# Deformable-sampling layers: gather-index staging moved from GpSimd to ScalarE, with the handshakes rewritten

A Trainium2 kernel in raw Bass, reviewed for correctness before it was run.

## The reference

~~~python
import numpy as np
import jax
import jax.numpy as jnp
def _softmax(x, axis=-1):
    return jax.nn.softmax(x, axis=axis)
def _gelu(x):
    return jax.nn.gelu(x, approximate=True)
def _silu(x):
    return jax.nn.silu(x)
def _sigmoid(x):
    return jax.nn.sigmoid(x)
def _layernorm(x, axis=-1, eps=1e-05):
    m = jnp.mean(x, axis=axis, keepdims=True)
    v = jnp.var(x, axis=axis, keepdims=True)
    return (x - m) / jnp.sqrt(v + eps)
def _scatter_add(tgt, idx, src, axis=0):
    return tgt.at[idx].add(src)
def _segment_sum(src, seg, n):
    return jax.ops.segment_sum(src, seg, n)
kernel_name = 'mk_conv_preact_d4_conv_nchw256_r2_007c32'
def setup_inputs(seed: int=0):
    np.random.seed(seed)
    _w = jnp.asarray
    def _rec_inputs():
        import jax
        import jax.numpy as jnp
        _gk = jax.random.key(seed)
        x = -0.0001732 + 1 * jax.random.normal(jax.random.fold_in(_gk, 1), (2, 128, 48, 48), jnp.float32)
        return x
    x = _rec_inputs()
    def _L0_conv_setup():
        import jax, jax.numpy as jnp
        import numpy as np
        K = 3
        PAD = 1
        STRIDE = 1
        DIL = 1
        def _bilinear_gather(feat, y, x):
            B, C, H, W = feat.shape
            feat_flat = feat.reshape(B, C, H * W)
            y0 = jnp.floor(y)
            x0 = jnp.floor(x)
            out = jnp.zeros((B, C) + y.shape[1:], feat.dtype)
            for yi in (y0, y0 + 1.0):
                for xi in (x0, x0 + 1.0):
                    wgt = (1.0 - jnp.abs(y - yi)) * (1.0 - jnp.abs(x - xi))
                    valid = (yi >= 0) & (yi <= H - 1) & (xi >= 0) & (xi <= W - 1)
                    yc = jnp.clip(yi, 0, H - 1).astype(jnp.int32)
                    xc = jnp.clip(xi, 0, W - 1).astype(jnp.int32)
                    idx = (yc * W + xc).reshape(B, 1, -1)
                    g = jnp.take_along_axis(feat_flat, idx, axis=2).reshape(B, C, *y.shape[1:])
                    out = out + g * (wgt * valid)[:, None]
            return out
        key = jax.random.key(seed)
        k1, k2, k3, k4, k5 = jax.random.split(key, 5)
        B, Cin, Cout, H, W = (2, 128, 128, 48, 48)
        x = jax.random.normal(k1, (B, Cin, H, W), jnp.float32)
        pw_w = jax.random.normal(k2, (Cout, Cin), jnp.float32) / np.sqrt(Cin)
        off_w = jax.random.normal(k3, (2 * K * K, Cout), jnp.float32) * 0.01
        off_b = jax.random.normal(k4, (2 * K * K,), jnp.float32) * 0.5
        dw_w = jax.random.normal(k5, (Cout, K, K), jnp.float32) / K
        return {'x': x, 'pw_w': pw_w, 'off_w': off_w, 'off_b': off_b, 'dw_w': dw_w}
    _L0_conv_all = _L0_conv_setup()
    _L0_conv_in = {k: v for k, v in _L0_conv_all.items() if k in ('pw_w', 'off_w', 'off_b', 'dw_w')}
    del _L0_conv_all
    def _L1_conv_setup():
        import jax, jax.numpy as jnp
        import numpy as np
        C = 128
        K = 7
        PAD = (K - 1) // 2
        RED = 4
        EPS = 1e-05
        key = jax.random.key(seed)
        k0, k1, k2 = jax.random.split(key, 3)
        B, H, W = (4, 56, 56)
        x = jax.random.normal(k0, (B, C, H, W), jnp.float32)
        w1 = jax.random.normal(k1, (C // RED, C), jnp.float32) * 0.05
        b1 = jnp.zeros((C // RED,), jnp.float32)
        gamma = jnp.ones((C // RED,), jnp.float32)
        beta = jnp.zeros((C // RED,), jnp.float32)
        w2 = jax.random.normal(k2, (K * K * C, C // RED), jnp.float32) * 0.05
        b2 = jnp.zeros((K * K * C,), jnp.float32)
        return dict(x=x, w1=w1, b1=b1, gamma=gamma, beta=beta, w2=w2, b2=b2)
    _L1_conv_all = _L1_conv_setup()
    _L1_conv_in = {k: v for k, v in _L1_conv_all.items() if k in ('w1', 'b1', 'gamma', 'beta', 'w2', 'b2')}
    del _L1_conv_all
    def _L2_conv_setup():
        import jax, jax.numpy as jnp
        import numpy as np
        KH, KW = (3, 3)
        K = KH * KW
        PAD, STRIDE, DIL = (1, 1, 1)
        def _conv(x, w, b):
            y = jax.lax.conv_general_dilated(x, w, (STRIDE, STRIDE), ((PAD, PAD), (PAD, PAD)), rhs_dilation=(DIL, DIL), dimension_numbers=('NCHW', 'OIHW', 'NCHW'))
            return y + b[None, :, None, None]
        def _bilinear_gather(x, py, px):
            B, C, H, W = x.shape
            y0 = jnp.floor(py)
            x0 = jnp.floor(px)
            wy1 = py - y0
            wx1 = px - x0
            wy0 = 1.0 - wy1
            wx0 = 1.0 - wx1
            xf = x.reshape(B, C, H * W)
            def g(yi, xi):
                valid = (yi >= 0) & (yi < H) & (xi >= 0) & (xi < W)
                yc = jnp.clip(yi, 0, H - 1).astype(jnp.int32)
                xc = jnp.clip(xi, 0, W - 1).astype(jnp.int32)
                idx = (yc * W + xc).reshape(B, -1)
                v = jax.vmap(lambda im, ix: im[:, ix])(xf, idx)
                v = v.reshape(B, C, *yi.shape[1:])
                return v * valid[:, None].astype(x.dtype)
            return (wy0 * wx0)[:, None] * g(y0, x0) + (wy0 * wx1)[:, None] * g(y0, x0 + 1) + (wy1 * wx0)[:, None] * g(y0 + 1, x0) + (wy1 * wx1)[:, None] * g(y0 + 1, x0 + 1)
        key = jax.random.key(seed)
        k1, k2, k3 = jax.random.split(key, 3)
        B, C, H, W = (8, 128, 32, 32)
        x = jax.random.normal(k1, (B, C, H, W), dtype=jnp.float32)
        w_om = jax.random.normal(k2, (3 * K, C, KH, KW), dtype=jnp.float32) * 0.01
        b_om = jnp.zeros((3 * K,), dtype=jnp.float32)
        w_dc = jax.random.normal(k3, (C, C, KH, KW), dtype=jnp.float32) * (1.0 / np.sqrt(C * K))
        b_dc = jnp.zeros((C,), dtype=jnp.float32)
        return {'x': x, 'w_om': w_om, 'b_om': b_om, 'w_dc': w_dc, 'b_dc': b_dc}
    _L2_conv_all = _L2_conv_setup()
    _L2_conv_in = {k: v for k, v in _L2_conv_all.items() if k in ('w_om', 'b_om', 'w_dc', 'b_dc')}
    del _L2_conv_all
    def _L3_conv_setup():
        import jax, jax.numpy as jnp
        import numpy as np
        CHANNEL = 128
        NUM_HEADS = 8
        HEAD_DIM = CHANNEL // NUM_HEADS
        key = jax.random.key(seed)
        k0, k1, k2, k3, k4 = jax.random.split(key, 5)
        s = 1.0 / np.sqrt(CHANNEL)
        return {'x': jax.random.normal(k0, (16, CHANNEL, 32, 32), dtype=jnp.float32), 'Wq': jax.random.uniform(k1, (CHANNEL, CHANNEL), jnp.float32, -s, s), 'Wk': jax.random.uniform(k2, (CHANNEL, CHANNEL), jnp.float32, -s, s), 'Wv': jax.random.uniform(k3, (CHANNEL, CHANNEL), jnp.float32, -s, s), 'Wo': jax.random.uniform(k4, (CHANNEL, CHANNEL), jnp.float32, -s, s)}
    _L3_conv_all = _L3_conv_setup()
    _L3_conv_in = {k: v for k, v in _L3_conv_all.items() if k in ('Wq', 'Wk', 'Wv', 'Wo')}
    del _L3_conv_all
    return {'x': x, 'L0_conv_pw_w': _L0_conv_in['pw_w'], 'L0_conv_off_w': _L0_conv_in['off_w'], 'L0_conv_off_b': _L0_conv_in['off_b'], 'L0_conv_dw_w': _L0_conv_in['dw_w'], 'L1_conv_w1': _L1_conv_in['w1'], 'L1_conv_b1': _L1_conv_in['b1'], 'L1_conv_gamma': _L1_conv_in['gamma'], 'L1_conv_beta': _L1_conv_in['beta'], 'L1_conv_w2': _L1_conv_in['w2'], 'L1_conv_b2': _L1_conv_in['b2'], 'L2_conv_w_om': _L2_conv_in['w_om'], 'L2_conv_b_om': _L2_conv_in['b_om'], 'L2_conv_w_dc': _L2_conv_in['w_dc'], 'L2_conv_b_dc': _L2_conv_in['b_dc'], 'L3_conv_Wq': _L3_conv_in['Wq'], 'L3_conv_Wk': _L3_conv_in['Wk'], 'L3_conv_Wv': _L3_conv_in['Wv'], 'L3_conv_Wo': _L3_conv_in['Wo']}
def reference(x, L0_conv_pw_w, L0_conv_off_w, L0_conv_off_b, L0_conv_dw_w, L1_conv_w1, L1_conv_b1, L1_conv_gamma, L1_conv_beta, L1_conv_w2, L1_conv_b2, L2_conv_w_om, L2_conv_b_om, L2_conv_w_dc, L2_conv_b_dc, L3_conv_Wq, L3_conv_Wk, L3_conv_Wv, L3_conv_Wo):
    import jax
    import jax.numpy as jnp
    def _L0_conv_ref(x, pw_w, off_w, off_b, dw_w):
        import jax, jax.numpy as jnp
        import numpy as np
        K = 3
        PAD = 1
        STRIDE = 1
        DIL = 1
        def _bilinear_gather(feat, y, x):
            B, C, H, W = feat.shape
            feat_flat = feat.reshape(B, C, H * W)
            y0 = jnp.floor(y)
            x0 = jnp.floor(x)
            out = jnp.zeros((B, C) + y.shape[1:], feat.dtype)
            for yi in (y0, y0 + 1.0):
                for xi in (x0, x0 + 1.0):
                    wgt = (1.0 - jnp.abs(y - yi)) * (1.0 - jnp.abs(x - xi))
                    valid = (yi >= 0) & (yi <= H - 1) & (xi >= 0) & (xi <= W - 1)
                    yc = jnp.clip(yi, 0, H - 1).astype(jnp.int32)
                    xc = jnp.clip(xi, 0, W - 1).astype(jnp.int32)
                    idx = (yc * W + xc).reshape(B, 1, -1)
                    g = jnp.take_along_axis(feat_flat, idx, axis=2).reshape(B, C, *y.shape[1:])
                    out = out + g * (wgt * valid)[:, None]
            return out
        B, _, H, W = x.shape
        C = pw_w.shape[0]
        xp = jnp.einsum('bchw,oc->bohw', x, pw_w)
        off = jnp.einsum('bchw,oc->bohw', xp, off_w) + off_b[None, :, None, None]
        off = off.reshape(B, K * K, 2, H, W)
        oy, ox = (off[:, :, 0], off[:, :, 1])
        ky, kx = jnp.meshgrid(jnp.arange(K), jnp.arange(K), indexing='ij')
        ky = ky.reshape(-1).astype(jnp.float32)
        kx = kx.reshape(-1).astype(jnp.float32)
        gh = jnp.arange(H, dtype=jnp.float32) * STRIDE - PAD
        gw = jnp.arange(W, dtype=jnp.float32) * STRIDE - PAD
        base_y = gh[None, :, None] + (ky * DIL)[:, None, None]
        base_x = gw[None, None, :] + (kx * DIL)[:, None, None].transpose(0, 2, 1)
        y = base_y[None] + oy
        xc = base_x[None] + ox
        sampled = _bilinear_gather(xp, y, xc)
        out = jnp.einsum('bckhw,ck->bchw', sampled, dw_w.reshape(C, K * K))
        return out
    def _L1_conv_ref(x, w1, b1, gamma, beta, w2, b2):
        import jax, jax.numpy as jnp
        import numpy as np
        C = 128
        K = 7
        PAD = (K - 1) // 2
        RED = 4
        EPS = 1e-05
        B, Cc, H, W = x.shape
        h = jnp.einsum('oc,bchw->bohw', w1, x) + b1[None, :, None, None]
        mu = h.mean(axis=(0, 2, 3))
        var = h.var(axis=(0, 2, 3))
        h = (h - mu[None, :, None, None]) * jax.lax.rsqrt(var + EPS)[None, :, None, None]
        h = h * gamma[None, :, None, None] + beta[None, :, None, None]
        h = jax.nn.relu(h)
        wgt = jnp.einsum('oc,bchw->bohw', w2, h) + b2[None, :, None, None]
        wgt = wgt.reshape(B, Cc, K, K, H, W)
        xp = jnp.pad(x, ((0, 0), (0, 0), (PAD, PAD), (PAD, PAD)))
        out = jnp.zeros_like(x)
        for i in range(K):
            for j in range(K):
                out = out + wgt[:, :, i, j] * xp[:, :, i:i + H, j:j + W]
        return out
    def _L2_conv_ref(x, w_om, b_om, w_dc, b_dc):
        import jax, jax.numpy as jnp
        import numpy as np
        KH, KW = (3, 3)
        K = KH * KW
        PAD, STRIDE, DIL = (1, 1, 1)
        def _conv(x, w, b):
            y = jax.lax.conv_general_dilated(x, w, (STRIDE, STRIDE), ((PAD, PAD), (PAD, PAD)), rhs_dilation=(DIL, DIL), dimension_numbers=('NCHW', 'OIHW', 'NCHW'))
            return y + b[None, :, None, None]
        def _bilinear_gather(x, py, px):
            B, C, H, W = x.shape
            y0 = jnp.floor(py)
            x0 = jnp.floor(px)
            wy1 = py - y0
            wx1 = px - x0
            wy0 = 1.0 - wy1
            wx0 = 1.0 - wx1
            xf = x.reshape(B, C, H * W)
            def g(yi, xi):
                valid = (yi >= 0) & (yi < H) & (xi >= 0) & (xi < W)
                yc = jnp.clip(yi, 0, H - 1).astype(jnp.int32)
                xc = jnp.clip(xi, 0, W - 1).astype(jnp.int32)
                idx = (yc * W + xc).reshape(B, -1)
                v = jax.vmap(lambda im, ix: im[:, ix])(xf, idx)
                v = v.reshape(B, C, *yi.shape[1:])
                return v * valid[:, None].astype(x.dtype)
            return (wy0 * wx0)[:, None] * g(y0, x0) + (wy0 * wx1)[:, None] * g(y0, x0 + 1) + (wy1 * wx0)[:, None] * g(y0 + 1, x0) + (wy1 * wx1)[:, None] * g(y0 + 1, x0 + 1)
        B, C, H, W = x.shape
        om = _conv(x, w_om, b_om)
        offset = om[:, :2 * K].reshape(B, K, 2, H, W)
        mask = jax.nn.sigmoid(om[:, 2 * K:])
        dy, dx = (offset[:, :, 0], offset[:, :, 1])
        kh = jnp.repeat(jnp.arange(KH), KW)
        kw = jnp.tile(jnp.arange(KW), KH)
        ho = jnp.arange(H)
        wo = jnp.arange(W)
        py = ho[None, None, :, None] * STRIDE - PAD + kh[None, :, None, None] * DIL + dy
        px = wo[None, None, None, :] * STRIDE - PAD + kw[None, :, None, None] * DIL + dx
        sampled = _bilinear_gather(x, py, px)
        sampled = sampled * mask[:, None]
        w = w_dc.reshape(w_dc.shape[0], C, K)
        out = jnp.einsum('bckhw,ock->bohw', sampled, w) + b_dc[None, :, None, None]
        return out
    def _L3_conv_ref(x, Wq, Wk, Wv, Wo):
        import jax, jax.numpy as jnp
        import numpy as np
        CHANNEL = 128
        NUM_HEADS = 8
        HEAD_DIM = CHANNEL // NUM_HEADS
        b, c, h, w = x.shape
        s = h * w
        xt = x.reshape(b, c, s).transpose(0, 2, 1)
        def proj(W):
            y = jnp.einsum('bsc,dc->bsd', xt, W)
            return y.reshape(b, s, NUM_HEADS, HEAD_DIM).transpose(0, 2, 1, 3)
        q, k, v = (proj(Wq), proj(Wk), proj(Wv))
        scale = 1.0 / np.sqrt(HEAD_DIM).astype(np.float32)
        scores = jnp.einsum('bhqd,bhkd->bhqk', q, k) * scale
        attn = jax.nn.softmax(scores, axis=-1)
        out = jnp.einsum('bhqk,bhkd->bhqd', attn, v)
        out = out.transpose(0, 2, 1, 3).reshape(b, s, c)
        z = jnp.einsum('bsc,dc->bsd', out, Wo)
        return z.transpose(0, 2, 1).reshape(b, c, h, w)
    def _gn(v, G=32, eps=1e-05):
        B_, C_, H_, W_ = v.shape
        g = v.reshape(B_, G, C_ // G, H_, W_)
        m = jnp.mean(g, axis=(2, 3, 4), keepdims=True)
        s = jnp.var(g, axis=(2, 3, 4), keepdims=True)
        return ((g - m) / jnp.sqrt(s + eps)).reshape(v.shape)
    def _ln_c(v, eps=1e-06):
        m = jnp.mean(v, axis=1, keepdims=True)
        s = jnp.var(v, axis=1, keepdims=True)
        return (v - m) / jnp.sqrt(s + eps)
    def _ln_t(v, eps=1e-05):
        m = jnp.mean(v, axis=-1, keepdims=True)
        s = jnp.var(v, axis=-1, keepdims=True)
        return (v - m) / jnp.sqrt(s + eps)
    def _to_tokens(v):
        B_, C_, H_, W_ = v.shape
        return v.reshape(B_, C_, H_ * W_).transpose(0, 2, 1)
    def _from_tokens(t, like):
        B_, C_, H_, W_ = like.shape
        return t.transpose(0, 2, 1).reshape(B_, C_, H_, W_)
    x = x + _L0_conv_ref(_gn(x), L0_conv_pw_w, L0_conv_off_w, L0_conv_off_b, L0_conv_dw_w)
    x = x + _L1_conv_ref(_gn(x), L1_conv_w1, L1_conv_b1, L1_conv_gamma, L1_conv_beta, L1_conv_w2, L1_conv_b2)
    x = x + _L2_conv_ref(_gn(x), L2_conv_w_om, L2_conv_b_om, L2_conv_w_dc, L2_conv_b_dc)
    x = x + _L3_conv_ref(_gn(x), L3_conv_Wq, L3_conv_Wk, L3_conv_Wv, L3_conv_Wo)
    return x
_drawn_inputs = setup_inputs
def setup_inputs(seed=0):
    import zlib
    import numpy as np
    out = dict(_drawn_inputs(seed))
    spreads = {'L1_conv_b1': (0.0, 0.8),
     'L1_conv_gamma': (1.0, 0.2),
     'L1_conv_beta': (0.0, 0.1),
     'L1_conv_b2': (0.0, 0.1),
     'L2_conv_b_om': (0.0, 0.1),
     'L2_conv_b_dc': (0.0, 0.1)}
    factors = {'L3_conv_Wq': 8.0, 'L3_conv_Wk': 8.0, 'L3_conv_Wv': 6.014, 'L3_conv_Wo': 5.699}
    for name, (base, spread) in spreads.items():
        noise = np.random.default_rng([zlib.crc32(name.encode()), seed]).standard_normal(out[name].shape)
        drawn = base * np.exp(spread * noise) if base else spread * noise
        out[name] = jnp.asarray(drawn.astype(out[name].dtype))
    for name, factor in factors.items():
        out[name] = (out[name] * factor).astype(out[name].dtype)
    return out
~~~

## The kernel before

This version passed the check below.

Parts that the change does not touch are left out, as marked.

~~~python
from contextlib import ExitStack
import numpy as np
import concourse.bass as bass
from concourse import mybir
F32 = mybir.dt.float32
BF16 = mybir.dt.bfloat16
I32 = mybir.dt.int32
ALU = mybir.AluOpType
ACT = mybir.ActivationFunctionType
AX = mybir.AxisListType
B, C, H, W = 2, 128, 48, 48
S = H * W
N = B * S
GROUP = 4
ROWS = 8
CH = ROWS * W
NCH = S // CH
BANK = 512
K2 = 9
PW = 50
QT = 20
QN = QT * 128
GUARD = 64
TROWS = QN + GUARD
CORNERS = (0, 1, PW, PW + 1)
TILES = S // 128
PARTS = 2
SLOTS = 2
GROUPS = 3
GK = K2 // GROUPS
RO = 32
OT = 3
ROUNDS = NCH // OT
RT = TILES // ROUNDS
K7 = 7
TAPS = K7 * K7
RED = 32
IW = W + K7 - 1
IN = IW * IW
RP = 3 * RED
WQ = 4
HEADS, HD = 8, 16
NH = B * HEADS
KT = S // 128
QC = CH
NQC = S // QC
CHUNKS = NH * NQC
CT = 4
AHEAD = CT + 1
Q_PARTS = (0, 0, 0, 1, 1, 2)
K_PARTS = (0, 1, 2, 0, 1, 0)
KROWS = len(Q_PARTS) * HD
MROWS = 3
ERING = 3
class Chain:
    def __init__(self, eng, sem):
        self.eng, self.sem, self.count, self.base = eng, sem, 0, 0
    def link(self, ins):
        self.count += 1
        ins.then_inc(self.sem, 1)
        self.eng.wait_ge(self.sem, self.base + self.count)
def semaphores(ctx, nc, prefix, names):
    return {n: ctx.enter_context(nc.semaphore(f"{prefix}_{n}")) for n in names.split()}
GN_SEMS = "stats means var std norm gchain "
# ... lines 65 to 80 left out
    chain.link(nc.vector.tensor_copy(t["gm"][:, :, :].rearrange("p b e -> p (b e)"), t["ps"][:, 0, 0:2 * B]))
    chain.link(nc.vector.tensor_tensor(t["msq"][:, :], t["gm"][:, :, 0], t["gm"][:, :, 0], ALU.mult))
    nc.vector.tensor_tensor(t["var"][:, :], t["gm"][:, :, 1], t["msq"][:, :], ALU.subtract).then_inc(s["var"], 1)
    dve.wait_ge(s["std"], 1)
    chain.link(nc.vector.reciprocal(t["rstd"][:, :], t["std"][:, :]))
    for b in range(B):
        write(b, t["gm"][:, b, 0:1], t["rstd"][:, b:b + 1]).then_inc(s["norm"], 1)
def norm_tensor(nc, pe, s, t):
    pe.wait_ge(s["stats"], 1)
    nc.tensor.matmul(t["ps"][:, 0, 0:2 * B], t["gavg"][:, :], t["mv"][:, :, :].rearrange("p b e -> p (b e)"),
                     start=True, stop=True).then_inc(s["means"], 1)
def norm_scalar(nc, act, s, t):
    act.wait_ge(s["var"], 1)
    nc.scalar.activation(t["std"][:, :], t["var"][:, :], ACT.Sqrt, bias=t["eps"][:, 0:1]).then_inc(s["std"], 1)
def window(img, b, r, ky, kx):
    at = (ROWS * r + ky) * PW + kx
    return img[:, b, at:at + ROWS * PW].rearrange("p (r w) -> p r w", w=PW)[:, :, 0:W]
SAMPLE_SEMS = GN_SEMS + ("zeroed pw_mm image off_mm offs tok_mm tok ot_mm mask chain index table0 table1 "
                         "gap gaps copied gather00 gather01 gather02 gather10 gather11 gather12 first_corner weighed summed turned_mm turned out_mm added diag passed")
def sampling_layer(nc, g, modulated):
    TURNS = B * TILES // SLOTS
    with ExitStack() as ctx:
        def sb(name, shape, dt=F32):
            return ctx.enter_context(nc.sbuf_tensor(f"l{2 * modulated}_{name}", shape, dt))
        s = semaphores(ctx, nc, f"l{2 * modulated}", SAMPLE_SEMS)
        t = g
        ps = g["ps"]
        img = sb("img", [128, B, QN])
        offc = sb("offc", [OT * RO, B, ROUNDS, CH])
        tok = sb("tok", [128, B, QT, 128])
        yx = sb("yx", [128, TILES * K2, 2])
        fl = sb("fl", [128, TILES * K2, 2])
        ri = sb("ri", [128, TILES * K2, 2], I32)
        gt = sb("gt", [128, TILES * K2, 2])
        fr = sb("fr", [128, TILES * K2, 2])
        qi = sb("qi", [128, TILES * K2])
        idx = sb("idx", [128, B * TILES * K2], I32)
        wts = sb("wts", [128, B * TILES * K2 * 4])
        idx_s = sb("idx_s", [128, SLOTS, K2], I32)
        wts_s = sb("wts_s", [128, SLOTS, K2 * 4])
        corner = sb("corner", [128, SLOTS, K2, 4 * 128])
        samp = sb("samp", [128, SLOTS, K2, 128])
        turned = sb("turned", [128, SLOTS, K2 * 128])
        if modulated:
            mk = sb("mk", [128, B, TILES * K2])
            wk, offw, offb = g["w_dc"], g["w_om"], g["b_om"]
        else:
            wk = sb("wk", [128, K2, 128])
            offw, offb = g["off_w"], g["off_b"]
            xg = sb("xg", [128, N])
        gap = turned[0:GUARD, 0, 0:4 * 128]
        taps = K2 if modulated else 1
        table = [nc.dram_tensor(f"table{2 * modulated}_{b}", [TROWS, 4 * 128], F32).ap() for b in range(B)]
        gather = [[s[f"gather{slot}{gr}"] for gr in range(GROUPS)] for slot in range(SLOTS)]
        filled = [s["table0"], s["table1"]]
        with nc.Block() as block:
            @block.gpsimd
            def _(pool):
                nc.gpsimd.memset(gap, 0.0).then_inc(s["gap"], 1)
                nc.gpsimd.memset(img[:, :, :], 0.0).then_inc(s["zeroed"], 1)
                def tile(b, i, slot):
                    pool.wait_ge(s["first_corner"], GROUPS * i + GROUPS)
                    pool.sem_inc(s["passed"], 1)
                    nc.gpsimd.tensor_copy(idx_s[:, slot, :], idx[:, bass.ds(i * K2, K2)]).then_inc(s["copied"], 1)
                    pool.wait_ge(s["copied"], i + 1)
                    for gr in range(GROUPS):
                        pool.wait_ge(s["summed"], 3 * GROUPS * i + (3 * gr + 3))
                        pool.sem_inc(s["passed"], 1)
                        for k in range(gr * GK, (gr + 1) * GK):
                            nc.gpsimd.indirect_dma_start(
                                corner[:, slot, k, :], None, table[b],
                                bass.IndirectOffsetOnAxis(ap=idx_s[:, slot, k:k + 1], axis=0),
                            ).then_inc(gather[slot][gr], 16)
                for b in range(B):
                    pool.wait_ge(filled[b], 16 * len(CORNERS) * PARTS)
                    pool.wait_ge(s["index"], b + 1)
                    with pool.Fori(b * TILES // 2, (b + 1) * TILES // 2) as turn:
                        for slot in range(SLOTS):
                            tile(b, turn * SLOTS + slot, slot)
            @block.sync
            def _(sp):
                if not modulated:
                    load_first(sp, g)
                sp.wait_ge(s["gap"], 1)
                for b in range(B):
                    sp.dma_start(table[b][0:GUARD, :], gap).then_inc(s["gaps"], 16)
                    sp.dma_start(table[b][QN:TROWS, :], gap).then_inc(s["gaps"], 16)
                if not modulated:
                    load_rest(sp, g)
                sp.wait_ge(s["gaps"], 16 * 2 * B)
                for b, part in [(b, part) for b in range(B) for part in range(PARTS)]:
                    sp.wait_ge(s["tok"], b * QT // 4 + -(-(part + 1) * QT // (4 * PARTS)))
                    for j, d in enumerate(CORNERS):
                        lo = GUARD - d + part * QN // PARTS
                        sp.dma_start(table[b][lo:lo + QN // PARTS, j * 128:(j + 1) * 128]
                                     .rearrange("(t p) c -> p t c", p=128),
                                     tok[:, b, part * QT // PARTS:(part + 1) * QT // PARTS, :]) \
                            .then_inc(filled[b], 16)
                if not modulated:
                    stack_weights(sp, g)
                for b in range(B):
                    sp.wait_ge(filled[b], 16 * len(CORNERS) * PARTS)
            @block.scalar
            def _(act):
                act.sem_inc(s["turned"], SLOTS)
                act.sem_inc(s["first_corner"], GROUPS * SLOTS)
                if not modulated:
                    act.wait_ge(g["first_loaded"], g["first_total"])
                norm_scalar(nc, act, s, t)
                if modulated:
                    nc.scalar.activation(mk[:, 0, 0:1], g["eps"][:, 0:1], ACT.Sigmoid)
                act.wait_ge(s["zeroed"], 1)
                for b in range(B):
                    if not modulated:
                        for r in range(NCH):
                            n = b * NCH + r
                            act.wait_ge(s["pw_mm"], n + 1)
                            nc.scalar.copy(window(img, b, r, 1, 1),
                                           ps[:, n % 2, 0:CH].rearrange("p (r w) -> p r w", w=W)) \
                                .then_inc(s["image"], 1)
                    for q in range(QT // 4):
                        n = b * (QT // 4) + q
                        act.wait_ge(s["tok_mm"], n + 1)
                        nc.scalar.copy(tok[:, b, 4 * q:4 * q + 4, :].rearrange("p t c -> p (t c)"),
                                       ps[:, 4 + n % 2, :]).then_inc(s["tok"], 1)
                    for rd in range(ROUNDS):
                        n = b * ROUNDS + rd
                        act.wait_ge(s["off_mm"], n + 1)
                        nc.scalar.activation(offc[:, b, rd, :], ps[0:OT * RO, 2 + n % 2, 0:CH],
                                             ACT.Identity, bias=offb[:, 0:1]).then_inc(s["offs"], 1)
                    if modulated:
                        act.wait_ge(s["ot_mm"], b + 1)
                        nc.scalar.activation(
                            mk[:, b, :].rearrange("p (a t k) -> p a t k", a=ROUNDS, k=K2),
                            ps[:, 6:8, 0:RT * RO].rearrange("p a (t r) -> p a t r", r=RO)[:, :, :, 2 * K2:3 * K2],
                            ACT.Sigmoid).then_inc(s["mask"], 1)
                act.wait_ge(s["gaps"], 16 * 2 * B)
                act.wait_ge(s["index"], B)
                def first_corner(turn, slot):
                    i = turn * SLOTS + slot
                    act.wait_ge(s["summed"], 3 * GROUPS * i + 3 * GROUPS)
                    nc.scalar.copy(wts_s[:, slot, :], wts[:, bass.ds(i * K2 * 4, K2 * 4)]).then_inc(s["weighed"], 1)
                    act.wait_ge(s["weighed"], i + 1)
                    act.wait_ge(s["turned_mm"], i + 1)
                    for gr in range(GROUPS):
                        act.wait_ge(gather[slot][gr], turn * (16 * GK) + 16 * GK)
                        for k in range(gr * GK, (gr + 1) * GK):
                            last = nc.scalar.activation(samp[:, slot, k, :], corner[:, slot, k, 0:128],
                                                        ACT.Copy, scale=wts_s[:, slot, 4 * k:4 * k + 1])
                        last.then_inc(s["first_corner"], 1)
                def take_turned(turn, slot):
                    i = turn * SLOTS + slot
                    act.wait_ge(s["turned_mm"], i + (1 + SLOTS))
                    act.wait_ge(s["out_mm"], i + 1)
                    nc.scalar.copy(turned[:, slot, :].rearrange("p (a n) -> p a n", a=3),
                                   ps[:, 3 * slot:3 * slot + 3, 0:CH]).then_inc(s["turned"], 1)
                first_corner(0, 0)
                with act.Fori(0, TURNS - 1) as turn:
                    first_corner(turn, 1)
                    take_turned(turn, 0)
                    first_corner(turn + 1, 0)
                    take_turned(turn, 1)
                first_corner(TURNS - 1, 1)
                take_turned(TURNS - 1, 0)
                take_turned(TURNS - 1, 1)
            @block.vector
            def _(dve):
                dve.sem_inc(s["summed"], 3 * GROUPS * SLOTS)
                dve.sem_inc(s["added"], SLOTS)
                if modulated:
                    def write(b, mean, rstd):
                        dve.wait_ge(s["zeroed"], 1)
                        return nc.vector.tensor_scalar(
                            img[:, b, PW + 1:PW + 1 + H * PW].rearrange("p (r w) -> p r w", w=PW)[:, :, 0:W],
                            g["x"][:, b * S:(b + 1) * S].rearrange("p (r w) -> p r w", w=W),
                            mean, rstd, ALU.subtract, ALU.mult)
                else:
                    def write(b, mean, rstd):
                        return nc.vector.tensor_scalar(xg[:, b * S:(b + 1) * S], g["x"][:, b * S:(b + 1) * S],
                                                       mean, rstd, ALU.subtract, ALU.mult)
                norm_vector(nc, dve, s, t, write, loaded=None if modulated else g["x_loaded"])
                if not modulated:
                    dve.wait_ge(g["first_loaded"], g["first_total"])
                    for k in range(K2):
                        last = nc.vector.tensor_scalar(wk[:, k, :], g["ident"][:, :], g["dw"][:, k:k + 1], None,
                                                       ALU.mult)
                    last.then_inc(s["diag"], 1)
                chain = Chain(dve, s["chain"])
                for b in range(B):
# ... lines 270 to 284 left out
                    if modulated:
                        chain.link(nc.vector.tensor_tensor(gt[:, :, 0], gt[:, :, 0], mk[:, b, :], ALU.mult))
                        chain.link(nc.vector.tensor_tensor(fr[:, :, 0], fr[:, :, 0], mk[:, b, :], ALU.mult))
                    w4 = wts[:, b * TILES * K2 * 4:(b + 1) * TILES * K2 * 4] \
                        .rearrange("p (n j) -> p n j", j=4)
                    for j, (wy, wx) in enumerate(((gt, gt), (gt, fr), (fr, gt), (fr, fr))):
                        nc.vector.tensor_tensor(w4[:, :, j], wy[:, :, 0], wx[:, :, 1], ALU.mult)
                    chain.link(nc.vector.scalar_tensor_tensor(qi[:, :], fl[:, :, 0], float(PW), fl[:, :, 1],
                                                              ALU.mult, ALU.add))
                    last = nc.vector.tensor_scalar(idx[:, b * TILES * K2:(b + 1) * TILES * K2], qi[:, :],
                                                   float(GUARD + PW + 1), None, ALU.add)
                    last.then_inc(s["index"], 1)
                    dve.wait_ge(s["index"], b + 1)
                    if not modulated and b == 0:
                        split_weights(nc, dve, g)
                def sum_corners(turn, slot):
                    i = turn * SLOTS + slot
                    for gr in range(GROUPS):
                        dve.wait_ge(s["first_corner"], GROUPS * i + (GROUPS * SLOTS + gr + 1))
                        for j in range(1, 4):
                            for k in range(gr * GK, (gr + 1) * GK):
                                last = nc.vector.scalar_tensor_tensor(
                                    samp[:, slot, k, :], corner[:, slot, k, j * 128:(j + 1) * 128],
                                    wts_s[:, slot, 4 * k + j:4 * k + j + 1], samp[:, slot, k, :],
                                    ALU.mult, ALU.add)
                            last.then_inc(s["summed"], 1)
                            if j < 3:
                                dve.wait_ge(s["summed"], 3 * GROUPS * i + (3 * GROUPS * SLOTS + 3 * gr + j))
                def add(turn, slot):
                    i = turn * SLOTS + slot
                    dve.wait_ge(s["out_mm"], i + (1 + SLOTS))
                    xt = g["x"][:, bass.ds(i * 128, 128)]
                    if modulated:
                        ins = nc.vector.scalar_tensor_tensor(xt, ps[:, 6 + slot, 0:128], g["b_dc"][:, 0:1], xt,
                                                             ALU.add, ALU.add)
                    else:
                        ins = nc.vector.tensor_tensor(xt, ps[:, 6 + slot, 0:128], xt, ALU.add)
                    ins.then_inc(s["added"], 1)
                    dve.wait_ge(s["added"], i + (1 + SLOTS))
                    nc.vector.bn_stats(g["bst"][:, :, :, :].rearrange("p b t e -> p (b t e)")[:, bass.ds(i * 6, 6)], xt)
                sum_corners(0, 0)
                with dve.Fori(0, TURNS - 1) as turn:
                    sum_corners(turn, 1)
                    add(turn, 0)
                    sum_corners(turn + 1, 0)
                    add(turn, 1)
                sum_corners(TURNS - 1, 1)
                add(TURNS - 1, 0)
                add(TURNS - 1, 1)
            @block.tensor
            def _(pe):
                if not modulated:
                    pe.wait_ge(g["first_loaded"], g["first_total"])
                norm_tensor(nc, pe, s, t)
                for b in range(B):
                    pe.wait_ge(s["norm"], b + 1)
                    if not modulated:
                        for r in range(NCH):
                            n = b * NCH + r
                            if n >= 2:
                                pe.wait_ge(s["image"], n - 1)
                            nc.tensor.matmul(ps[:, n % 2, 0:CH], g["pw"][:, :], xg[:, n * CH:(n + 1) * CH],
                                             start=True, stop=True).then_inc(s["pw_mm"], 1)
                        pe.wait_ge(s["image"], (b + 1) * NCH)
                    for q in range(QT // 4):
# ... lines 350 to 370 left out
                    if b:
                        pe.wait_ge(s["index"], b)
                    for rd in range(ROUNDS):
                        into = ps[:, 6 + rd, 0:RT * RO].rearrange("p (j i r) -> p j i r", j=OT, r=RO)
                        for i in range(CH // 128):
                            last = nc.tensor.matmul(into[:, :, i, :], offc[:, b, rd, i * 128:(i + 1) * 128],
                                                    g["ident"][0:OT * RO, 0:OT * RO], start=True, stop=True)
                    last.then_inc(s["ot_mm"], 1)
                pe.wait_ge(s["tok"], B * QT // 4)
                pe.wait_ge(s["index"], B)
                if not modulated:
                    pe.wait_ge(s["diag"], 1)
                pe.sem_inc(s["turned_mm"], SLOTS)
                pe.sem_inc(s["out_mm"], SLOTS)
                with pe.Fori(0, TURNS) as turn:
                    for slot in range(SLOTS):
                        i = turn * SLOTS + slot
                        pe.wait_ge(s["summed"], 3 * GROUPS * i + 3 * GROUPS * (SLOTS + 1))
                        pe.wait_ge(s["turned"], i + 1)
                        for k in range(K2):
                            last = nc.tensor.transpose(ps[:, 3 * slot + k // 3, (k % 3) * 128:(k % 3 + 1) * 128],
                                                       samp[:, slot, k, :], g["ident"][:, :])
                        last.then_inc(s["turned_mm"], 1)
                        pe.wait_ge(s["turned"], i + 1 + SLOTS)
                        pe.wait_ge(s["added"], i + 1)
                        for k in range(K2):
                            last = nc.tensor.matmul(ps[:, 6 + slot, 0:128], wk[:, k, :],
                                                    turned[:, slot, k * 128:(k + 1) * 128],
                                                    start=(k == 0), stop=(k == K2 - 1))
                        last.then_inc(s["out_mm"], 1)
INV_SEMS = GN_SEMS + ("zeroed ones padded red_mm red rvar rstd rnorm chain relu first rest second prepared "
                      "wgt_mm products dsum psum acc_mm added")
def involution_layer(nc, g):
    with ExitStack() as ctx:
        def sb(name, shape, dt=F32):
            return ctx.enter_context(nc.sbuf_tensor(f"l1_{name}", shape, dt))
# ... lines 407 to 423 left out
        RING = K7
        ACC = 7
        PAIRS = B * NCH // 2
        TP, RW = 2 * TAPS, 2 * K7
        ADDS_READING = {0: 1, 1: 3, 3: 4}
        ADD_AT = 5
        FULL = (((1, 0), (3, 2), (3, 1), (6, 3)), True, (5, 6))
        LESS_POOL = (((1, 0), (3, 2), (3, 1)), True, (3, 5, 6))
        LESS_VECTOR = (((1, 0), (3, 2), (3, 1), (4, 3)), False, (4, 5, 6))
        KINDS = [FULL, FULL, FULL, LESS_VECTOR, FULL, FULL, LESS_POOL]
# ... lines 434 to 443 left out
        with nc.Block() as block:
            @block.gpsimd
            def _(pool):
                nc.gpsimd.memset(pad[:, :, :], 0.0).then_inc(s["zeroed"], 1)
                pool.wait_ge(s["zeroed"], 1)
                nc.gpsimd.memset(mov_a[RP:RP + 1, :], 1.0).then_inc(s["ones"], 1)
                pool.wait_ge(s["ones"], 1)
                nc.gpsimd.memset(mov_b[RP:RP + 2, :], 1.0).then_inc(s["ones"], 1)
                pool.wait_ge(s["ones"], 2)
                for b in range(B):
                    pool.wait_ge(s["norm"], b + 1)
                    nc.gpsimd.tensor_copy(
                        pad[:, b, 3 * IW:3 * IW + H * IW].rearrange("p (r w) -> p r w", w=IW)[:, :, 3:3 + W],
                        xg[:, b * S:(b + 1) * S].rearrange("p (r w) -> p r w", w=W)).then_inc(s["padded"], 1)
                with pool.Fori(0, PAIRS) as pair:
                    for row in range(RW):
                        q = row % 2
                        def add(i, j):
                            nc.gpsimd.tensor_tensor(prod[:, q, i, :], prod[:, q, i, :], prod[:, q, j, :],
                                                    ALU.add).then_inc(s["psum"], 1)
                        done = pair * TP + (row * K7 + RING)
# ... lines 465 to 474 left out
            def _(act):
# ... lines 476 to 483 left out
                def prepare(c, h):
                    at = bass.ds(c * CH, CH)
                    act.wait_ge(s["rest"], c + 1)
                    nc.scalar.activation(relu[:, h, :], red[:, at], ACT.Relu, bias=shift[:, 0:1],
# ... lines 488 to 490 left out
                    act.wait_ge(s["first"], c + 1)
                    nc.scalar.copy(mov_a[0:2 * RED, at], first[0:2 * RED, h, :])
                    nc.scalar.copy(mov_b[0:RED, at], first[0:RED, h, :])
                    act.wait_ge(s["rest"], c + (1 + 2))
                    nc.scalar.copy(mov_b[RED:2 * RED, at], rest[RED:2 * RED, h, :])
                    nc.scalar.copy(mov_a[2 * RED:RP, at], rest[2 * RED:RP, h, :]).then_inc(s["second"], 1)
                for c in range(2):
                    prepare(c, c)
# ... lines 499 to 502 left out
            def _(dve):
                def write(b, mean, rstd):
                    return nc.vector.tensor_scalar(xg[:, b * S:(b + 1) * S], g["x"][:, b * S:(b + 1) * S],
                                                   mean, rstd, ALU.subtract, ALU.mult)
                norm_vector(nc, dve, s, g, write, stats=TILES)
                chain = Chain(dve, s["chain"])
                for n in range(B * NCH):
# ... lines 510 to 517 left out
                nc.vector.tensor_tensor(shift[:, :], g["beta"][:, :], shift[:, :], ALU.subtract).then_inc(s["rnorm"], 1)
                dve.sem_inc(s["rest"], 2)
                def take_rest(c, h):
                    dve.wait_ge(s["first"], c + 1)
# ... lines 522 to 535 left out
                def into_x(c):
                    xt = g["x"][:, bass.ds(c * CH, CH)]
                    nc.vector.tensor_tensor(xt, ps[:, ACC, 0:CH], xt, ALU.add).then_inc(s["added"], 1)
                STEPS = {2: (take_rest, 0), 5: (third_part, 0), 8: (take_rest, 1), 11: (third_part, 1)}
                def rows(pair, b, r2, first=False, last=False):
                    for row in range(RW):
                        half, ky = divmod(row, K7)
# ... lines 543 to 578 left out
            def _(pe):
                norm_tensor(nc, pe, s, g)
                for n in range(B * NCH):
# ... lines 582 to 584 left out
                    nc.tensor.matmul(ps[0:RP, n % 2, 0:CH], g["w1"][:, :], xg[:, n * CH:(n + 1) * CH],
                                     start=True, stop=True).then_inc(s["red_mm"], 1)
                pe.wait_ge(s["red"], B * NCH)
                pe.wait_ge(s["ones"], 2)
                pe.sem_inc(s["acc_mm"], 2)
                def weights(pair, row, kx):
# ... lines 591 to 595 left out
                    nc.tensor.matmul(ps[:, kx, 0:CH], g["wgt_b"][:, k * 128:(k + 1) * 128], mov_b[:, at],
                                     start=False, stop=True).then_inc(s["wgt_mm"], 1)
                def add(pair, row):
                    pe.wait_ge(s["psum"], pair * pool_adds(RW) + pool_adds(row + 1))
                    pe.wait_ge(s["dsum"], pair * vector_adds(RW) + vector_adds(row + 1))
                    pe.wait_ge(s["products"], pair * TP + ((row + 1) * K7 + RING))
                    if row % K7 == 0:
                        pe.wait_ge(s["added"], pair * 2 + (row // K7 + 1))
                    for j in kind(row)[2]:
                        last = nc.tensor.matmul(ps[:, ACC, 0:CH], g["ident"][:, :], prod[:, row % 2, j, :],
# ... lines 606 to 620 left out
ATT_SEMS = GN_SEMS + ("const proj part1 part2 split v_mm v_all stored kmax0 kmax1 key0 key1 query0 query1 query2 "
                      "v_slot st_mm exp av_mm a_mm max negmax nsplit rows_mm rows o_sb ot_mm ochain out z_in "
                      "zt_mm zt z_mm z_added saved pchain passed")
def attention_layer(nc, g, out):
    with ExitStack() as ctx:
        def sb(name, shape, dt=F32):
            return ctx.enter_context(nc.sbuf_tensor(f"l3_{name}", shape, dt))
# ... lines 628 to 648 left out
        stack = nc.dram_tensor("qk_parts", [2 * 3 * B * 128, S], BF16).ap()
        ST, AB, AV, MISC = 0, 3, 6, 7
        RING = 3
# ... lines 652 to 654 left out
        KEY_LOADS = 16 * len(K_PARTS)
        PIECES = [[(0, 0, 0, CT * QC)],
                  [(0, CT * QC, 0, S - CT * QC), (1, 0, S - CT * QC, 2 * CT * QC - S)],
                  [(1, 2 * CT * QC - S, 0, CT * QC)]]
        BATCHES = len(PIECES)
        PAIRS = NH // 2
        UNITS = CT * KT
        V_TILES = N // 128
        ROWS_AT = (1, 6, 10, 15)
        TURN_AT = 3
        Z_AT = {5 + 2 * c: c for c in range(NCH)}
# ... lines 666 to 673 left out
        with nc.Block() as block:
            @block.sync
            def _(sp):
# ... lines 677 to 683 left out
                def keys(n, tile, slot, sem):
                    for i, p in enumerate(K_PARTS):
                        sp.dma_start(tile[HD * i:HD * (i + 1), slot, :],
                                     stack[bass.ds(n * HD + (3 + p) * B * 128, HD), :]).then_inc(sem[slot], 16)
                def queries(m, k):
                    for head, q0, at, n in PIECES[k]:
# ... lines 690 to 721 left out
            def _(pool):
# ... lines 723 to 726 left out
                chain.link(nc.gpsimd.tensor_copy(identb[:, :], g["ident"][:, :]))
                nc.gpsimd.memset(v_s[:, :, :, HD:HD + 1], 1.0).then_inc(s["const"], 1)
                for b in range(B):
                    for side in range(2):
# ... lines 731 to 741 left out
                def split_max(ga, slot):
# ... lines 743 to 748 left out
                    chain.link(nc.gpsimd.tensor_copy(n2, nr[:, slot, :]))
                    nc.gpsimd.tensor_tensor(n3, nr[:, slot, :], n2, ALU.subtract).then_inc(s["nsplit"], 1)
                for ga in range(AHEAD):
                    if ga >= 2:
# ... lines 753 to 778 left out
                for c in range(NCH):
                    if c >= 2:
                        pool.wait_ge(s["zt_mm"], c - 1)
                    gather_heads(nc.gpsimd, c).then_inc(s["z_in"], 1)
            @block.scalar
            def _(act):
# ... lines 785 to 801 left out
                def exp(step, kt, i):
# ... lines 803 to 805 left out
                    nc.scalar.activation(e[:, slot, i, :], ps[:, ST + (kt * CT + i) % RING, 0:QC], ACT.Exp).then_inc(s["exp"], 1)
                def rows(gr, slot, i):
                    act.wait_ge(s["rows_mm"], gr + 1)
                    nc.scalar.copy(qs[KROWS:KROWS + MROWS, slot, i * QC:(i + 1) * QC],
                                   ps[KROWS:KROWS + MROWS, MISC, 0:QC]).then_inc(s["rows"], 1)
# ... lines 811 to 817 left out
                def pair(m, last):
                    for k in range(BATCHES):
# ... lines 820 to 829 left out
                        act.wait_ge(s["ot_mm"], gb + 1)
                        nc.scalar.copy(o_s[:, :], ps[:, AV, 0:QC]).then_inc(s["o_sb"], 1)
                with act.Fori(0, PAIRS - 1) as m:
                    pair(m, False)
                pair(PAIRS - 1, True)
                for c in range(NCH, B * NCH):
                    act.wait_ge(s["zt_mm"], c + 1)
                    act.wait_ge(s["z_mm"], c - 1)
                    nc.scalar.copy(z_t[:, c % 2, :], ps[:, z_banks(c)[0], 0:CH]).then_inc(s["zt"], 1)
            @block.vector
            def _(dve):
# ... lines 841 to 918 left out
            def _(pe):
                norm_tensor(nc, pe, s, g)
                for b in range(B):
                    pe.wait_ge(s["norm"], b + 1)
                    for side in range(2):
                        for r in range(NCH):
# ... lines 925 to 927 left out
                            nc.tensor.matmul(ps[:, n % 2, 0:CH], g["wqk"][:, side, :],
                                             xg[:, b * S + r * CH:b * S + (r + 1) * CH],
                                             start=True, stop=True).then_inc(s["proj"], 1)
                pe.wait_ge(s["part2"], 2 * 2 * B * NCH)
                pe.wait_ge(s["const"], 1)
# ... lines 933 to 941 left out
                def by_query(m, chunk, u):
                    if chunk % CT == 0 and u == 0:
                        turn, slot = divmod(chunk // CT, BATCHES)
                        loads = 16 * len(Q_PARTS) * len(PIECES[slot])
                        pe.wait_ge(query[slot], m * loads + (turn + 1) * loads)
                    if chunk % NQC == 0 and u == 0:
                        pe.wait_ge(kmax[chunk // NQC % 2], m * KEY_LOADS + (chunk // NQC // 2 + 1) * KEY_LOADS)
                    pe.wait_ge(s["max"], m * (2 * NQC * KT) + (chunk * KT + u + 1))
                    q0 = chunk % CT * QC + (u // NQC) * 128
                    nc.tensor.matmul(ps[:, AB + u % RING, 0:CH], qs[0:KROWS, chunk // CT % BATCHES, q0:q0 + 128],
                                     ka[:, chunk // NQC % 2, (u % NQC) * CH:(u % NQC + 1) * CH],
                                     start=True, stop=True).then_inc(s["a_mm"], 1)
                def rows(gr, slot):
                    pe.wait_ge(s["nsplit"], gr + 1)
                    for i in range(3):
                        last = nc.tensor.matmul(ps[KROWS:KROWS + MROWS, MISC, i * 128:(i + 1) * 128],
# ... lines 958 to 965 left out
                def values(n):
                    if n >= 2:
                        pe.wait_ge(s["v_all"], n - 1)
                    nc.tensor.matmul(ps[:, ST + n % 2, 0:128], xg[:, n * 128:(n + 1) * 128], g["wv"][:, :],
                                     start=True, stop=True).then_inc(s["v_mm"], 1)
                for ga in range(AHEAD):
                    for u in range(KT):
# ... lines 973 to 1035 left out
                def project(c):
# ... lines 1037 to 1039 left out
                    nc.tensor.matmul(ps[:, z_banks(c)[1], 0:CH], g["wo"][:, :], z_t[:, c % 2, :],
                                     start=True, stop=True).then_inc(s["z_mm"], 1)
                pe.sem_inc(s["o_sb"], 1)
                pe.sem_inc(s["out"], 1)
# ... lines 1044 to 1054 left out
CONSTS = [
# ... lines 1056 to 1062 left out
FIRST = 7
# ... lines 1064 to 1079 left out
def stack_weights(sp, g):
    sp.wait_ge(g["split"], 8)
    M = TAPS * C // WQ
# ... lines 1083 to 1094 left out
def program(nc, x, consts, out):
    with ExitStack() as ctx:
        g = {name: ctx.enter_context(nc.sbuf_tensor(f"c_{name}", shape, F32)) for name, shape in CONSTS}
        for name, shape in (("bst", [128, B, TILES, 6]), ("mv", [128, B, 2]), ("msq", [128, B]), ("gm", [128, B, 2]),
                            ("var", [128, B]), ("std", [128, B]), ("rstd", [128, B]), ("eps", [128, 1])):
            g[name] = ctx.enter_context(nc.sbuf_tensor(f"n_{name}", shape, F32))
        g["in_x"], g["consts"] = x, consts
        g["x"] = ctx.enter_context(nc.sbuf_tensor("x_map", [128, N], F32))
        g["ps"] = ctx.enter_context(nc.psum_tensor("ps", [128, 8, BANK], F32))
# ... lines 1104 to 1106 left out
        with nc.Block() as block:
            @block.gpsimd
            def _(pool):
                nc.gpsimd.memset(g["eps"][:, :], 1e-5).then_inc(g["first_loaded"], 1)
        with ExitStack() as held:
            for name, rows in (("wgt_a", RP + 1), ("wgt_b", RP + 2)):
                g[name] = held.enter_context(nc.sbuf_tensor(name, [rows, TAPS * C], BF16))
            with ExitStack() as parts:
                g["wp"] = [parts.enter_context(nc.sbuf_tensor(f"wp{i}", [WQ * RED, TAPS * C // WQ], BF16))
                           for i in range(3)]
                g["bp"] = [parts.enter_context(nc.sbuf_tensor(f"bp{i}", [TAPS, C], BF16)) for i in range(3)]
# ... lines 1118 to 1149 left out
def kernel(**inputs):
# ... lines 1151 to 1157 left out
    aps = {k: nc.dram_tensor(f"in_{k}", v.shape, mybir.dt.from_np(v.dtype), kind="ExternalInput").ap()
           for k, v in arrays.items()}
    out = nc.dram_tensor("out", (B, C, S), F32, kind="ExternalOutput").ap()
# ... lines 1161 to 1164 left out
~~~

## The change

The change takes the per-tile copy of gather indices into `idx_s` off the GpSimd queue, so that engine only issues indirect DMAs in the tile loop. ScalarE preloads the indices of the first two tiles once image 0's indices exist. It then stages tile `i + SLOTS` at the end of `first_corner`, when tile `i`'s gathers have landed. The `copied` semaphore now also tells GpSimd that the first-corner reads are done, so the `first_corner` credit of `GROUPS * SLOTS` is dropped, and `idx` gains a zeroed tail for the one staging copy past the last tile.

~~~diff
--- before.py
+++ after.py
@@ -95,9 +95,10 @@
 def window(img, b, r, ky, kx):
     at = (ROWS * r + ky) * PW + kx
     return img[:, b, at:at + ROWS * PW].rearrange("p (r w) -> p r w", w=PW)[:, :, 0:W]
 SAMPLE_SEMS = GN_SEMS + ("zeroed pw_mm image off_mm offs tok_mm tok ot_mm mask chain index table0 table1 "
-                         "gap gaps copied gather00 gather01 gather02 gather10 gather11 gather12 first_corner weighed summed turned_mm turned out_mm added diag passed")
+                         "gap gaps copied gather00 gather01 gather02 gather10 gather11 gather12 first_corner "
+                         "weighed summed turned_mm turned out_mm added diag passed")
 def sampling_layer(nc, g, modulated):
     TURNS = B * TILES // SLOTS
     with ExitStack() as ctx:
         def sb(name, shape, dt=F32):
@@ -113,9 +114,9 @@
         ri = sb("ri", [128, TILES * K2, 2], I32)
         gt = sb("gt", [128, TILES * K2, 2])
         fr = sb("fr", [128, TILES * K2, 2])
         qi = sb("qi", [128, TILES * K2])
-        idx = sb("idx", [128, B * TILES * K2], I32)
+        idx = sb("idx", [128, (B * TILES + SLOTS) * K2], I32)
         wts = sb("wts", [128, B * TILES * K2 * 4])
         idx_s = sb("idx_s", [128, SLOTS, K2], I32)
         wts_s = sb("wts_s", [128, SLOTS, K2 * 4])
         corner = sb("corner", [128, SLOTS, K2, 4 * 128])
@@ -136,13 +137,11 @@
         with nc.Block() as block:
             @block.gpsimd
             def _(pool):
                 nc.gpsimd.memset(gap, 0.0).then_inc(s["gap"], 1)
+                nc.gpsimd.memset(idx[:, B * TILES * K2:], 0)
                 nc.gpsimd.memset(img[:, :, :], 0.0).then_inc(s["zeroed"], 1)
                 def tile(b, i, slot):
-                    pool.wait_ge(s["first_corner"], GROUPS * i + GROUPS)
-                    pool.sem_inc(s["passed"], 1)
-                    nc.gpsimd.tensor_copy(idx_s[:, slot, :], idx[:, bass.ds(i * K2, K2)]).then_inc(s["copied"], 1)
                     pool.wait_ge(s["copied"], i + 1)
                     for gr in range(GROUPS):
                         pool.wait_ge(s["summed"], 3 * GROUPS * i + (3 * gr + 3))
                         pool.sem_inc(s["passed"], 1)
@@ -182,9 +181,10 @@
                     sp.wait_ge(filled[b], 16 * len(CORNERS) * PARTS)
             @block.scalar
             def _(act):
                 act.sem_inc(s["turned"], SLOTS)
-                act.sem_inc(s["first_corner"], GROUPS * SLOTS)
+                def take_indices(i, slot):
+                    nc.scalar.copy(idx_s[:, slot, :], idx[:, bass.ds(i * K2, K2)]).then_inc(s["copied"], 1)
                 if not modulated:
                     act.wait_ge(g["first_loaded"], g["first_total"])
                 norm_scalar(nc, act, s, t)
                 if modulated:
@@ -213,22 +213,28 @@
                         nc.scalar.activation(
                             mk[:, b, :].rearrange("p (a t k) -> p a t k", a=ROUNDS, k=K2),
                             ps[:, 6:8, 0:RT * RO].rearrange("p a (t r) -> p a t r", r=RO)[:, :, :, 2 * K2:3 * K2],
                             ACT.Sigmoid).then_inc(s["mask"], 1)
+                    if b == 0:
+                        act.wait_ge(s["index"], 1)
+                        for slot in range(SLOTS):
+                            take_indices(slot, slot)
                 act.wait_ge(s["gaps"], 16 * 2 * B)
                 act.wait_ge(s["index"], B)
-                def first_corner(turn, slot):
+                def first_corner(turn, slot, last=False):
                     i = turn * SLOTS + slot
                     act.wait_ge(s["summed"], 3 * GROUPS * i + 3 * GROUPS)
                     nc.scalar.copy(wts_s[:, slot, :], wts[:, bass.ds(i * K2 * 4, K2 * 4)]).then_inc(s["weighed"], 1)
                     act.wait_ge(s["weighed"], i + 1)
                     act.wait_ge(s["turned_mm"], i + 1)
                     for gr in range(GROUPS):
                         act.wait_ge(gather[slot][gr], turn * (16 * GK) + 16 * GK)
                         for k in range(gr * GK, (gr + 1) * GK):
-                            last = nc.scalar.activation(samp[:, slot, k, :], corner[:, slot, k, 0:128],
+                            ins = nc.scalar.activation(samp[:, slot, k, :], corner[:, slot, k, 0:128],
                                                         ACT.Copy, scale=wts_s[:, slot, 4 * k:4 * k + 1])
-                        last.then_inc(s["first_corner"], 1)
+                        ins.then_inc(s["first_corner"], 1)
+                    if not last:
+                        take_indices(i + SLOTS, slot)
                 def take_turned(turn, slot):
                     i = turn * SLOTS + slot
                     act.wait_ge(s["turned_mm"], i + (1 + SLOTS))
                     act.wait_ge(s["out_mm"], i + 1)
@@ -239,9 +245,9 @@
                     first_corner(turn, 1)
                     take_turned(turn, 0)
                     first_corner(turn + 1, 0)
                     take_turned(turn, 1)
-                first_corner(TURNS - 1, 1)
+                first_corner(TURNS - 1, 1, last=True)
                 take_turned(TURNS - 1, 0)
                 take_turned(TURNS - 1, 1)
             @block.vector
             def _(dve):
@@ -299,9 +305,9 @@
                         split_weights(nc, dve, g)
                 def sum_corners(turn, slot):
                     i = turn * SLOTS + slot
                     for gr in range(GROUPS):
-                        dve.wait_ge(s["first_corner"], GROUPS * i + (GROUPS * SLOTS + gr + 1))
+                        dve.wait_ge(s["first_corner"], GROUPS * i + (gr + 1))
                         for j in range(1, 4):
                             for k in range(gr * GK, (gr + 1) * GK):
                                 last = nc.vector.scalar_tensor_tensor(
                                     samp[:, slot, k, :], corner[:, slot, k, j * 128:(j + 1) * 128],
~~~

## The check

The check is the build for the chip, then a run in the instruction-level simulator with its race detector on. The run must end, and the outputs must be finite and agree with the reference within bounds. The ways it can end:

A. it passes
B. a data race: two accesses to the same memory (SBUF, PSUM or DRAM) that nothing orders, a PSUM bank conflict among them
C. a semaphore race: a wait that different increments can meet, or an increment or clear that is not ordered with a wait and can change what the wait sees
D. deadlock or hang: instructions wait on each other for ever, whether the build finds the cycle, the simulator stops, or the run times out
E. NaN or inf turns up in an output or on the way
F. wrong values: finite, but they differ from the reference by more than the check allows
G. a read of memory that was never written or still holds another tile's data, or an access out of bounds
H. the build refuses the kernel: no space, an operand or instruction that the hardware rules do not allow, or a check of the builder such as low-precision accumulation
I. the chip stops the program with an error

## The review, before the run

Constants: `B * TILES` = 36 tiles, `SLOTS` = 2, `TURNS` = 18, `GROUPS` = `GK` = 3.

**`idx_s`.** ScalarE writes it and the indirect DMAs read it.
- Read after write: `take_indices` runs in the order 0, 1, then 2 (end of tile 0), 3, and so on up to 36. So `copied >= i + 1` holds exactly when tile i's indices are staged, and `pool.wait_ge(s["copied"], i + 1)` is the right count.
- Write after read: `take_indices(i + SLOTS, slot)` comes after `act.wait_ge(gather[slot][gr], turn * (16 * GK) + 16 * GK)` for all three groups. That is the full count for the three DMAs of each group. The next increments on those semaphores need the following `copied`, so no later DMA can fill the count early.

**`corner`.** The removed `first_corner` wait protected columns 0:128. `copied` value i+1 comes from a ScalarE instruction issued after the activations of tile i−2, so it gives the same order. Columns 128:512 are still guarded by `summed >= 9i + 3gr + 3`. With its credit of 18 this means group gr of tile i−2.

**`first_corner`.** The credit of 6 is gone from ScalarE and from the Vector wait, now `GROUPS * i + (gr + 1)`. Tile 0, group 0 waits for 1; tile 35, group 2 waits for 108 = 36 × 3. No other visible code uses the semaphore.

**Deadlock at start.** ScalarE now waits for `index` 1 inside its b loop. Image 0's index needs `offs` and, when modulated, `mask`; ScalarE has issued both by then. PE issues image 0's `ot_mm` before its image 1 work, and the `index` wait there is under `if b:`. No cycle forms.

**Deadlock in steady state.** The gather for tile 2t+2 needs `copied` 2t+3, produced at the end of tile 2t, and the sums of tile 2t. Both precede the `first_corner(turn + 1, 0)` that waits for that gather.

**Bounds and the tail.** The largest trip is turn 16: `first_corner(17, 0)` has i = 34 and copies tile 36, columns 324:333 of 342. The last slot-1 call passes `last=True`. Tile 36's indices are staged but never gathered, and 37 `copied` increments against waits up to 36 are harmless. Copies for tiles 18 to 35 follow `act.wait_ge(s["index"], B)`; the two preloads follow `index` 1.

**Tail initialisation.** This deserves the least trust. `nc.gpsimd.memset(idx[:, B * TILES * K2:], 0)` carries no increment. It is covered only by the next GpSimd instruction, which increments `zeroed`, and ScalarE waits for `zeroed` before its b loop. By the Trainium skill's "GPSIMD Engine Reference", each core takes its share of the next instruction only after finishing the previous one, and completion needs all eight cores. So `zeroed` implies the tail is written. The kernel relies on a last-instruction increment on other engines already. A detector with a stricter rule for GpSimd would report a race here.

**Numerics.** Even if an int32 to int32 ScalarE copy passed through fp32 (the skill's "ScalarE: Activation LUTs" gives FP32 internal compute), it would keep integers below 2^24. Indices address `TROWS` = 2624 rows, far below 2^24, so they are exact.

**Space.** `idx` grows by 72 bytes per partition. Layer 0 is heavy: the visible tensors of that layer come to about 139 KB, plus `x`, the held weights and the constants. The exact headroom is hidden, but 72 bytes is small.

**Naming.** The inner variable became `ins`, so the `last` parameter is not shadowed.

**Unchanged and still consistent.** `samp` (waits on `summed` and `turned_mm`), `wts_s`, `turned` against `gap`, and the PSUM banks.

Chances: A 0.88, B 0.04, C 0.01, D 0.02, E 0.005, F 0.015, G 0.01, H 0.015, I 0.005.

Forecast: A

## The result

The version passed the check.

## Which parts matter

Each of these was run through the same check:

- the change without its part at lines 228 to 230 (from `last = nc.scalar.activation(samp[:, slot, k, :], corner[:, slot, k, 0:`) of the kernel before: deadlocked ("DeadlockException: Deadlock detected! / simulate(): machine quiescent with 17 timeline(s) still parked — deadlock: /   core 0 I-1071: parked on SemWait { wait: SyncWait { sync_type: semaphore, id: 138, ant_name: Some("l0_turned"), wait_mode: sem_ge_reg, wait_value: None, wait_reg: Some("PE_tmp_1068") }, receive_overhead_ns: 12 }")
- the change without its part at lines 243 to 303 (from `first_corner(TURNS - 1, 1)`) of the kernel before: deadlocked ("DeadlockException: Deadlock detected! / simulate(): machine quiescent with 17 timeline(s) still parked — deadlock: /   core 0 I-1045: parked on SemWait { wait: SyncWait { sync_type: semaphore, id: 136, ant_name: Some("l0_summed"), wait_mode: sem_ge_reg, wait_value: None, wait_reg: Some("PE_tmp_1041") }, receive_overhead_ns: 12 }")

## Why

The change moves one link between engines (`copied`) and recounts another (`first_corner`), and the two ends of each have to move together. The two runs with a part left out show one case each.

**`copied` is counted per tile.** GpSimd waits `pool.wait_ge(s["copied"], i + 1)`. ScalarE stages tiles 0 and 1 before its tile loop and tile `i + SLOTS` at the end of `first_corner`.
- Without the part that adds `take_indices(i + SLOTS, slot)`, only the two preloads increment `copied`, so GpSimd stops at its wait for 3, before tile 2's gathers.
- In code order, ScalarE's loop trip 0 runs `first_corner(0, 1)`, `take_turned(0, 0)`, `first_corner(1, 0)`, `take_turned(0, 1)`. It stops in the third, tile 2, at the gather wait for 96.
- PE in its trip 0, slot 1, has `turned` at 2 + 1 = 3 and waits for `i + 1 + SLOTS` = 4. The fourth increment lies in `take_turned(0, 1)`, behind ScalarE's stop. The tool printed `l0_turned`, which agrees.

**`first_corner` lost its credit at both ends.** ScalarE no longer adds `GROUPS * SLOTS` = 6, and Vector now waits for `GROUPS * i + (gr + 1)`.
- The second run kept the old Vector wait, which is 7 for tile 0, group 0.
- ScalarE completes `first_corner(0, 0)` and `first_corner(0, 1)`, which gives 6. It then reaches `take_turned(0, 0)`, which waits for `turned_mm` 3.
- That increment follows PE's wait for `summed` 27, where only the credit of 18 exists. Vector, the holder, is at its first corner wait. The tool printed `l0_summed`, which agrees.
- That run also lacked `last=True`, but it stopped long before that line. Without the flag the extra copy would read columns 333:342 of 342, still inside `idx`; a run with only that missing was not run.

**`idx_s` is reused safely.** ScalarE overwrites a slot only after `act.wait_ge(gather[slot][gr], turn * (16 * GK) + 16 * GK)` for all three groups. This is the full count, and the next DMAs on those semaphores need the following `copied`. Staging before that wait could have changed indices still being read; not run.

**`corner` is ordered twice.** `copied` i + 1 follows tile i−2's activations in ScalarE's program. In addition, `summed` at `3 * GROUPS * i + (3 * gr + 3)`, less its credit, means Vector has summed group gr of tile i−2. Vector began that only after `first_corner` for the group. So the removed GpSimd wait had become redundant.

**The preload closes no cycle.** Image 0's `index` depends on ScalarE work already issued above it. PE issues image 0's `ot_mm` before its image 1 work.

**The tail of `idx`.** `first_corner(17, 0)` has i = 34 and stages tile 36 from columns 324:333. The memset covers 324:342. It has no increment of its own; the next GpSimd memset increments `zeroed`, and ScalarE waits for that. The pass shows the detector accepted this. It does not show by which rule, nor what happens without the memset (not run). Tile 36's indices feed no gather.

No timing is shown, so any gain in speed is unsettled.

## On a chip

The tail memset of `idx` has no increment of its own and is ordered to ScalarE through later GpSimd work, first the following instruction's increment of `zeroed`; no chip run is shown. The Trainium skill's "GPSIMD Engine Reference" says consecutive Pool instructions are no barrier between cores but that an instruction completes only when all eight cores are done, so the order follows if each core's earlier writes land first, which is an inference. By the code, the values at risk are staged for tile 36 and never used as gather indices.

## The review in hindsight

The forecast was right. Two steps decided it: the count that `copied` reaches i + 1 exactly when tile i is staged, and the check that the credit of 6 left both ends of `first_corner` ("Tile 0, group 0 waits for 1"). The two runs with a part left out deadlock at exactly these links.

The tail memset was rightly named as the least trusted place. The step from `zeroed` to "the tail is written" went a little beyond the page, which speaks of the completion of one instruction, not of an earlier one's writes.

The `corner` paragraph rested the order of columns 0:128 on `copied` and kept `summed` for columns 128:512. It could have noted that `summed` already covers the first columns too, because Vector's sums start after `first_corner` for that group. That would have closed the removed wait with a second line.

## What to carry to other kernels

When a staging copy moves to another engine, recount its semaphore from the first trip: preloads plus one increment per tile against the consumer's wait. When a starting credit is dropped, change every wait that included it, since one left behind can deadlock, as the second run does on the first trip. Before accepting a removed wait, find the remaining wait that implies it, if need be through a third engine. In a deadlock report, a printed waiter may be far from the missing increment, so walk back in code order to the engine that holds it.
